# A change to a kernel

A Trainium2 kernel in Tile for eight cores. Each change is traced through the code before it is run; then its result is given, and at the end why.

## The inputs

From the reference program:

~~~python
kernel_name = 'mk_perceiver_d1_seqx_r4_3a2d67'
~~~

The reference program's inputs, by name, type and shape, before any split over the cores:

~~~text
x: bfloat16 [64, 64, 256]
ctx_1024: bfloat16 [64, 256, 256]
L0_xattn_Wq: bfloat16 [256, 256]
L0_xattn_bq: bfloat16 [256]
L0_xattn_Wk: bfloat16 [256, 256]
L0_xattn_bk: bfloat16 [256]
L0_xattn_Wv: bfloat16 [256, 256]
L0_xattn_bv: bfloat16 [256]
L0_xattn_Wo: bfloat16 [256, 256]
L0_xattn_bo: bfloat16 [256]
L0_attn_w_qkv: bfloat16 [256, 768]
L0_attn_b_qkv: bfloat16 [768]
L0_attn_w_out: bfloat16 [256, 256]
L0_attn_b_out: bfloat16 [256]
L0_ffn_w_gate: bfloat16 [1024, 256]
L0_ffn_w_up: bfloat16 [1024, 256]
L0_ffn_w_down: bfloat16 [256, 1024]
~~~

## The kernel

This version passes the check below.

~~~python
from contextlib import ExitStack
from concourse import mybir, bass
import concourse.tile as tile
from concourse.libnrt import PhysicalAddress
from concourse.masks import make_identity
from concourse.replica_groups import get_dma_mask_from_physical, logical_to_physical_core_id
BF = mybir.dt.bfloat16
F16 = mybir.dt.float16
F32 = mybir.dt.float32
AF = mybir.ActivationFunctionType
OP = mybir.AluOpType
AX = mybir.AxisListType
PSUM = bass.MemoryType.PSUM
MAGIC = 1536.0
NEG = -1.0e38
EPS = 1e-5
SAFE_LO, SAFE_HI = 2.0**-60, 2.0**60
CORES = [list(range(8))]
WARM = 8
DEFAULT = {"zk": "D", "fyi": "D", "obv": "D", "fyc": "D", "fmx": "D", "h": "D", "fs": "D", "qd": "D", "kT": "D", "va": "A", "ox": "D", "yT": "D", "lnev": "D", "sqd": "D", "skd": "D", "svd": "A", "o2": "D", "wabs": "A", "wev": "D", "hi": "D"}
ORDER = """
idn warm dcon bipe pk00 lnst0 dcon2 lnrs0 lnxn0 bidv pcon lnpt0 lnev0 pk01 q00 kT01 kT00@A qd00@A q10 qd10 pv00
va00 pv01 bip s011 s001 e001 va01@D bid pv10 pk11 pk10 pv11 lnst1 va10 kT10 e011 pv21 kT11@A lnrs1 lnxn1 s000
s101 pk21 va21@D e000 va11@D e101 kT21@A wabs@D pk31 lnpt1 lnev1 kT31 s010 s100 wg1o wps wpt e010 pv30 q01 wg1
va30@D e100 qd01 wg1w q11 pk30 kT30 qd11 s110 e110 s111 e111 po00 po10 xb0 po01 po11 nx0 nx1 s310 e310 s300
wtern tx0 pv31 ox0 tx1 ox1 e300 pk20 kT20 s301 s311 va31 xb1 pw0 xb2 e301 wg2o pw1 wtp x10 st0 x11 po30 e311 rs0
st1 rs1 wev@A x1b0 s201 s210 po31 x1b1 e201 pv20 e210 xn0 pt0 nx3 tx3 va20 s200 xn1 yT0 s211 e200 pt1 ox3 pw3
sq0 sk0 wg2 e211 xb3 skd0@A yT1 sq1 x13 po20 po21 st3 sqd1@A sqd0 rs3 zs00 xn3 nx2 zs01 pt3 sk1 yT3 ze01 x1b3
skd1 ze00 tx2 sv0 svd0 sq3 zk01@Q zs11 zs10 ox2 pw2 ze11 ze10 sk3 zk00 skd3@A sqd3 p20 sv1 x12 zk11@Q st2 n20
zs31 zk10 rs2 zs30 xn2 svd1 ze30 sv3 t20 svd3 p21 pt2 o20 ze31 n21 w20 t21 yT2@A zk30@Q zk31@Q x20 sk2 fst0 fyc0
fya0 sv2 o21@A sq2 p23 n23 skd2@A wg2w w21 frs0 fsc0 fyi0 sqd2@A zs21 svd2 zs20 t23 ze21 x1b2 o23@A ze20 zk21@Q
x21 fpt0 fyT0 w23 fst1 gu00 x23 fyc1@A zk20 fst3 fya1 p22 gu01 fmx0@Q sg00 n22 t22 frs1 up00 fsc1 fyi1 fpt1 fyc3
fya3 frs3 fyT1 o22@A w22 fsc3 fmx1@Q sg01 up01 h00@Q fyi3@A x22 fst2 gu11 sg11 up11 fpt3 fyc2 h01@Q gu10 sg10
fyT3 gu30 fya2 am0 up10 frs2 fsc2 fyi2@A fmx3@Q sg30 up30 gu31 h11@Q fm0 hi0 fs0@Q sg31 open up31 fmx2@Q fpt2
fyT2 ph0 gu20 sg20 h10 hT0 py0 am1 fm1 h30@Q fin0 h31@Q am3 snd0 out0 gu21 up20 h20@Q hi1@A ck ph1 sg21 up21 fm3
hT1 h21 hi3@A am2 fs3@Q fm2 ph3 fs1@Q hi2 cka py1 hT3 cks ph2 py3 fin1 fs2 ckw ckp snd1 out1 hT2 py2 fin3 snd3
out3 ckf fin2 snd2 out2
"""
def input_shard_spec():
    a = ("core_a", "core_b", "hbm")
    return {
        "x": (a, None, None),
        "ctx_1024": (a, None, None),
        "L0_ffn_w_gate": (a, None),
        "L0_ffn_w_up": (a, None),
        "L0_ffn_w_down": (None, a),
    }
def kernel(tc, ins, outs):
    nc = tc.nc
    with (
        tc.tile_pool(name="cst", bufs=1) as cst,
        tc.tile_pool(name="big", bufs=1) as big,
        tc.tile_pool(name="wk", bufs=1) as wk,
        tc.tile_pool(name="psS", bufs=2, space=PSUM) as psS,
        tc.tile_pool(name="psM", bufs=4, space=PSUM) as psM,
    ):
        nc.scalar.preload_act_table_set("exp_and_others")
        x_sb = cst.tile([128, 4, 256], BF, name="x_sb")
        cT = cst.tile([128, 2, 2048], BF, name="cT")
        wT = cst.tile([128, 4, 2, 256], BF, name="wT")
        wqkv = cst.tile([128, 2, 768], BF, name="wqkv")
        wout = cst.tile([128, 2, 256], BF, name="wout")
        brow = cst.tile([4, 128], BF, name="brow")
        brow2 = cst.tile([8, 128], BF, name="brow2")
        bo_b = cst.tile([128, 2, 256], BF, name="bo_b")
        wgu = cst.tile([128, 2, 256], BF, name="wgu")
        wdn = cst.tile([128, 2, 128], BF, name="wdn")
        def rows(ap):
            return ap.rearrange("(c p) f -> p c f", p=128)
        cv = ins["ctx_1024"][:, :, :].rearrange("b t f -> (b t) f")
        xv = rows(ins["x"][:, :, :].rearrange("b t f -> (b t) f"))
        ld = nc.sync.dma_start
        def ldw(i):
            n = ["Wq", "Wk", "Wv", "Wo"][i]
            nc.sync.dma_start_transpose(out=wT[:, i], in_=ins["L0_xattn_" + n][:, :])
        def ldc(g):
            nc.sync.dma_start_transpose(out=cT[:, :, 512 * g : 512 * g + 512], in_=cv[512 * g : 512 * g + 512, :])
        lda = nc.scalar.dma_start
        ld(out=x_sb[:, 0:2], in_=xv[:, 0:2])
        def ldb(dst, n):
            lda(out=dst, in_=ins[n][:].rearrange("(c p) -> c p", p=128))
        ldb(brow[0:2, :], "L0_xattn_bq")
        ldb(brow[2:4, :], "L0_xattn_bk")
        lda(out=x_sb[:, 2:4], in_=xv[:, 2:4])
        ldb(brow2[0:2, :], "L0_xattn_bv")
        ldb(brow2[2:8, :], "L0_attn_b_qkv")
        ldw(1)
        ldc(0)
        ldw(0)
        ldw(2)
        ldc(1)
        ld(out=wgu[:, 0], in_=ins["L0_ffn_w_gate"][:, :])
        ld(out=wgu[:, 1], in_=ins["L0_ffn_w_up"][:, :])
        ld(out=wdn[:], in_=rows(ins["L0_ffn_w_down"][:, :]))
        ldc(2)
        ldw(3)
        ldc(3)
        for i, n in enumerate(["L0_xattn_bo", "L0_attn_b_out"]):
            ld(out=bo_b[:, i], in_=ins[n][:].unsqueeze(0).to_broadcast([128, 256]))
        ld(out=wqkv[:], in_=rows(ins["L0_attn_w_qkv"][:, :]))
        ld(out=wout[:], in_=rows(ins["L0_attn_w_out"][:, :]))
        mhalf = cst.tile([128, 4], F32, name="mhalf")
        nc.vector.memset(mhalf[:], -0.5)
        junk_in = cst.tile([128, 512], BF, name="junk_in")
        nc.vector.memset(junk_in[:], 1.0)
        wsum = cst.tile([128, 4], F32, name="wsum")
        nc.vector.memset(wsum[:], 0.0)
        ident = cst.tile([128, 128], BF, name="ident")
        ones = cst.tile([128, 128], F32, name="ones")
        magic = cst.tile([128, 1], F32, name="magic")
        nmagic = cst.tile([128, 1], F32, name="nmagic")
        expo = cst.tile([128, 2], F32, name="expo")
        onee = cst.tile([128, 2], F32, name="onee")
        wneg = cst.tile([128, 4], F32, name="wneg")
        ident16 = cst.tile([128, 128], F16, name="ident16")
        mask8 = cst.tile([128, 8], F32, name="mask8")
        mask2 = cst.tile([128, 2], F32, name="mask2")
        vaug = big.tile([128, 16, 16, 17], BF, name="vaug")
        vaug2 = big.tile([128, 4, 16, 2, 17], BF, name="vaug2")
        cmask = cst.tile([128, 8, 64], BF, name="cmask")
        bias = cst.tile([128, 12], F32, name="bias")
        bmask = cst.tile([128, 4, 2], F32, name="bmask")
        BQ, BK, BV, BQ2, BK2, BV2 = 0, 2, 4, 6, 8, 10
        xnT = big.tile([128, 2, 512], BF, name="xnT")
        qbd = big.tile([128, 2, 2, 512], BF, name="qbd")
        kT = big.tile([128, 2, 2048], BF, name="kT")
        rec_all = big.tile([128, 16, 8], F32, name="rec_all")
        xb = big.tile([128, 4, 256], F32, name="xb")
        x1 = big.tile([128, 4, 256], F32, name="x1")
        x1b = big.tile([128, 4, 256], F32, name="x1b")
        x2 = big.tile([128, 4, 256], F32, name="x2")
        every = big.tile([128, 8, 4, 256], BF, name="every")
        mine = every[:, 0]
        wmean = cst.tile([128, 4], F32, name="wmean")
        wall = big.tile([128, 8, 6, 128], BF, name="wall")
        wparts = cst.tile([128, 8, 4], F32, name="wparts")
        wv3 = [wgu[:, 0], wgu[:, 1], wdn[:].rearrange("p c f -> p (c f)")]
        ov = outs[0][:, :, :].rearrange("b t f -> (b t) f").rearrange("(r c p) f -> p r c f", p=128, c=4)
        ops, T = {}, {}
        def op(*names):
            def deco(fn):
                for n in names:
                    key, idx = n if isinstance(n, tuple) else (n, ())
                    ops[key + "".join(map(str, idx))] = (fn, idx)
                return fn
            return deco
        def each(key, *dims):
            out = [()]
            for d in dims:
                out = [o + (k,) for o in out for k in range(d)]
            return [(key, o) for o in out]
        def psum(shape, key, dt=F32):
            T[key] = psM.tile(shape, dt, name="m" + key, tag="m")
            return T[key]
        def copy(eng, out, in_):
            if eng == "A":
                nc.scalar.copy(out, in_)
            else:
                nc.vector.tensor_copy(out, in_)
        def add_bias(eng, out, in_, col):
            if eng == "A":
                nc.scalar.activation(out, in_, AF.Identity, bias=bias[:, col : col + 1])
            else:
                nc.vector.tensor_scalar(out, in_, bias[:, col : col + 1], None, op0=OP.add)
        def q_blocks(eng, dst, src, col):
            for h in range(2):
                if eng == "A":
                    c = col if col < 2 else col - 4
                    nc.scalar.activation(
                        dst[:, h], src, AF.Identity, bias=bmask[:, c, h : h + 1], scale=mask2[:, h : h + 1]
                    )
                else:
                    nc.vector.tensor_scalar(
                        dst[:, h], src, bias[:, col : col + 1], mask2[:, h : h + 1], op0=OP.add, op1=OP.mult
                    )
        def wtile(shape, key, dt=BF, **kw):
            T[key] = wk.tile(shape, dt, name=key, **kw)
            return T[key]
        @op("idn")
        def _(e):
            make_identity(nc, ident[:])
        @op("dcon")
        def _(e):
            nc.vector.tensor_reduce(mask8[:], ident[:].rearrange("p (h e) -> p h e", e=16), axis=AX.X, op=OP.add)
            nc.vector.tensor_reduce(mask2[:], mask8[:].rearrange("p (j h) -> p h j", h=2), axis=AX.X, op=OP.add)
        @op("dcon2")
        def _(e):
            nc.vector.memset(ones[:], 1.0)
            for i in range(2):
                nc.vector.memset(expo[:, i : i + 1], (-0.5, 0.5)[i])
                nc.vector.memset(onee[:, i : i + 1], (1.0, EPS * EPS)[i])
            nc.vector.memset(magic[:], MAGIC)
            nc.vector.memset(nmagic[:], -MAGIC)
            nc.vector.tensor_copy(ident16[:], ident[:])
            nc.vector.memset(vaug[:, :, :, 16:17], 1.0)
        @op("pcon")
        def _(e):
            nc.gpsimd.memset(vaug2[:], 0.0)
            for b in range(2):
                nc.gpsimd.memset(vaug2[64 * b : 64 * b + 64, :, :, b, 16:17], 1.0)
            nc.gpsimd.memset(cmask[:], 1.0)
            for b in range(2):
                nc.gpsimd.affine_select(
                    out=cmask[64 * b : 64 * b + 64],
                    in_=cmask[64 * b : 64 * b + 64],
                    compare_op=OP.is_ge,
                    fill=0.0,
                    base=0,
                    pattern=[[0, 8], [1, 64]],
                    channel_multiplier=-1,
                )
        @op("warm")
        def _(e):
            junk_ps = psS.tile([128, 512], F32, name="junk_ps", tag="S")
            for _ in range(WARM):
                nc.tensor.matmul(junk_ps[:], ident[:], junk_in[:], start=True, stop=True)
        @op(*each("lnst", 2))
        def _(e, h):
            st, mv = wtile([128, 2, 6], f"lst{h}", F32), wtile([128, 2, 2], f"lmv{h}", F32)
            for i in range(2):
                nc.vector.bn_stats(st[:, i], x_sb[:, 2 * h + i])
            for i in range(2):
                nc.vector.bn_aggr(mv[:, i], st[:, i])
            nc.vector.tensor_scalar(wtile([128, 2], f"lve{h}", F32)[:], mv[:, :, 1], EPS, None, op0=OP.add)
        @op(*each("lnrs", 2))
        def _(e, h):
            nc.gpsimd.tensor_tensor(wtile([128, 2], f"lrs{h}", F32)[:], T[f"lve{h}"][:], mhalf[:, 0:2], op=OP.pow)
        def normal(dst, src, mv, rs):
            nc.vector.tensor_scalar(dst, src, mv, rs, op0=OP.subtract, op1=OP.mult)
        @op(*each("lnxn", 2))
        def _(e, h):
            xn = wtile([128, 2, 256], f"lxn{h}")
            for i in range(2):
                normal(xn[:, i], x_sb[:, 2 * h + i], T[f"lmv{h}"][:, i, 0:1], T[f"lrs{h}"][:, i : i + 1])
        @op(*each("lnpt", 2))
        def _(e, h):
            pt = psum([128, 2, 256], f"lpt{h}", BF)
            for i in range(2):
                for c in range(2):
                    nc.tensor.transpose(
                        pt[:, c, i * 128 : i * 128 + 128], T[f"lxn{h}"][:, i, c * 128 : c * 128 + 128], ident[:]
                    )
        @op(*each("lnev", 2))
        def _(e, h):
            copy(e, xnT[:, :, h * 256 : h * 256 + 256], T[f"lpt{h}"][:])
            if h == 1:
                nc.vector.tensor_scalar(wparts[:, 0], xnT[:, 0, 256:260], 0.0, None, op0=OP.mult)
        @op("bipe")
        def _(e):
            nc.tensor.transpose(psum([128, 4], "bi", BF)[:], brow[:], ident[0:4, 0:4])
        def masked_bias(i, c):
            nc.vector.tensor_tensor(
                bmask[:, 2 * i : 2 * i + 2],
                bias[:, c : c + 2].unsqueeze(2).to_broadcast([128, 2, 2]),
                mask2[:].unsqueeze(1).to_broadcast([128, 2, 2]),
                op=OP.mult,
            )
        @op("bidv")
        def _(e):
            nc.vector.tensor_copy(bias[:, 0:4], T["bi"][:])
            masked_bias(0, BQ)
        @op("bip")
        def _(e):
            nc.tensor.transpose(psum([128, 8], "bi2", BF)[:], brow2[:], ident[0:8, 0:8])
        @op("bid")
        def _(e):
            nc.vector.tensor_copy(bias[:, 4:12], T["bi2"][:])
            masked_bias(1, BQ2)
        @op(*each("xb", 4))
        def _(e, g):
            nc.gpsimd.tensor_tensor(xb[:, g], x_sb[:, g], bo_b[:, 0], op=OP.add)
        @op(*each("q", 2, 2))
        def _(e, hg, h):
            pq = psum([128, 256], f"q{hg}{h}")
            for ic in range(2):
                nc.tensor.matmul(
                    pq[:],
                    wT[:, 0, ic, hg * 128 : hg * 128 + 128],
                    xnT[:, ic, h * 256 : h * 256 + 256],
                    start=ic == 0,
                    stop=ic == 1,
                )
        @op(*each("qd", 2, 2))
        def _(e, hg, h):
            q_blocks(e, qbd[:, hg, :, h * 256 : h * 256 + 256], T[f"q{hg}{h}"][:], BQ + hg)
        @op(*each("pk", 4, 2))
        def _(e, g, hg):
            pk = psum([128, 512], f"pk{g}{hg}")
            for ic in range(2):
                nc.tensor.matmul(
                    pk[:],
                    wT[:, 1, ic, hg * 128 : hg * 128 + 128],
                    cT[:, ic, g * 512 : g * 512 + 512],
                    start=ic == 0,
                    stop=ic == 1,
                )
        @op(*each("kT", 4, 2))
        def _(e, g, hg):
            add_bias(e, kT[:, hg, g * 512 : g * 512 + 512], T[f"pk{g}{hg}"][:], BK + hg)
        @op(*each("pv", 4, 2))
        def _(e, g, b):
            pv = psum([128, 2, 256], f"pv{g}{b}")
            for kc in range(2):
                for ic in range(2):
                    c = 4 * g + 2 * b + kc
                    nc.tensor.matmul(
                        pv[:, kc], cT[:, ic, c * 128 : c * 128 + 128], wT[:, 2, ic], start=ic == 0, stop=ic == 1
                    )
        @op(*each("va", 4, 2))
        def _(e, g, b):
            c0 = 4 * g + 2 * b
            copy(e, vaug[:, c0 : c0 + 2, :, 0:16], T[f"pv{g}{b}"][:].rearrange("p k (h e) -> p k h e", e=16))
        @op(*each("s", 4, 2, 2))
        def _(e, g, b, jp):
            bb = 2 * g + b
            s = T[f"s{g}{b}{jp}"] = psS.tile([128, 2, 2, 2, 2, 64], F32, name="s", tag="S")
            for kc in range(2):
                for hg in range(2):
                    for jj in range(2):
                        r = 64 * jp + 32 * jj
                        nc.tensor.matmul(
                            s[:, jj, kc, hg],
                            kT[r : r + 32, hg, bb * 256 + kc * 128 : bb * 256 + kc * 128 + 128],
                            qbd[r : r + 32, hg, :, bb * 64 : bb * 64 + 64],
                            start=True,
                            stop=True,
                            tile_position=(r, 0),
                        )
        @op(*each("e", 4, 2, 2))
        def _(e, g, b, jp):
            ex = wtile([128, 2, 2, 2, 2, 64], f"e{g}{b}{jp}")
            nc.scalar.activation(ex[:], T[f"s{g}{b}{jp}"][:], AF.Exp, scale=0.25)
        @op(*each("po", 4, 2))
        def _(e, g, b):
            if b == 0:
                psum([128, 2, 8, 17], f"po{g}")
            for i in range(8):
                for kc in range(2):
                    for hg in range(2):
                        nc.tensor.matmul(
                            T[f"po{g}"][64 * hg : 64 * hg + 64, b, i],
                            T[f"e{g}{b}{i // 4}"][:, (i // 2) % 2, kc, hg, i % 2],
                            vaug[:, 4 * g + 2 * b + kc, 8 * hg + i],
                            start=kc == 0,
                            stop=kc == 1,
                        )
        def normalize(v, slot, key):
            on = wtile([128, 2, 8, 16], key)
            nc.vector.reciprocal(rec_all[:, slot : slot + 2], v[:, :, :, 16])
            nc.vector.tensor_tensor(
                on[:],
                v[:, :, :, 0:16],
                rec_all[:, slot : slot + 2].unsqueeze(3).to_broadcast([128, 2, 8, 16]),
                op=OP.mult,
            )
        def out_T(key, on):
            pt = psum([128, 2, 128], key, BF)
            for b in range(2):
                nc.tensor.transpose(pt[:, b], on[:, b].rearrange("p i e -> p (i e)"), ident[:])
        def out_T2(e, key, pt, col):
            oT = wtile([128, 2, 128], key)
            if e == "A":
                for hg in range(2):
                    nc.scalar.activation(
                        oT[:, hg].rearrange("p (b q) -> p b q", b=2),
                        pt[:, :, 64 * hg : 64 * hg + 64],
                        AF.Identity,
                        bias=bias[:, col + hg : col + hg + 1],
                    )
            else:
                nc.vector.tensor_tensor(
                    oT[:].rearrange("p h (b q) -> p h b q", b=2),
                    pt[:].rearrange("p b (h q) -> p h b q", h=2),
                    bias[:, col : col + 2].unsqueeze(2).unsqueeze(3).to_broadcast([128, 2, 2, 64]),
                    op=OP.add,
                )
        def out_proj(key, oT, W):
            pw = psum([128, 256], key)
            for hg in range(2):
                nc.tensor.matmul(pw[:], oT[:, hg], W[:, hg], start=hg == 0, stop=hg == 1)
        @op(*each("nx", 4))
        def _(e, g):
            normalize(T[f"po{g}"][:], 2 * g, f"on{g}")
        @op(*each("tx", 4))
        def _(e, g):
            out_T(f"tx{g}", T[f"on{g}"])
        @op(*each("ox", 4))
        def _(e, g):
            out_T2(e, f"oT{g}", T[f"tx{g}"], BV)
        @op(*each("pw", 4))
        def _(e, g):
            out_proj(f"pw{g}", T[f"oT{g}"], wT[:, 3])
        @op(*each("x1", 4))
        def _(e, g):
            nc.vector.tensor_tensor(x1[:, g], T[f"pw{g}"][:], xb[:, g], op=OP.add)
        @op(*each("x1b", 4))
        def _(e, g):
            nc.gpsimd.tensor_tensor(x1b[:, g], x1[:, g], bo_b[:, 1], op=OP.add)
        @op(*each("st", 4))
        def _(e, t):
            st, mv, ve = (wtile([128, k], f"b{n}{t}", F32) for n, k in (("st", 6), ("mv", 2), ("ve", 1)))
            nc.vector.bn_stats(st[:], x1[:, t])
            nc.vector.bn_aggr(mv[:], st[:])
            nc.vector.tensor_scalar(ve[:], mv[:, 1:2], EPS, None, op0=OP.add)
        @op(*each("rs", 4))
        def _(e, t):
            nc.gpsimd.tensor_tensor(wtile([128, 1], f"brs{t}", F32)[:], T[f"bve{t}"][:], mhalf[:, 0:1], op=OP.pow)
        @op(*each("xn", 4))
        def _(e, t):
            normal(wtile([128, 256], f"xn{t}")[:], x1[:, t], T[f"bmv{t}"][:, 0:1], T[f"brs{t}"][:])
        @op(*each("pt", 4))
        def _(e, t):
            pt = psum([128, 2, 128], f"pt{t}", BF)
            for c in range(2):
                nc.tensor.transpose(pt[:, c], T[f"xn{t}"][:, c * 128 : c * 128 + 128], ident[:])
        @op(*each("yT", 4))
        def _(e, t):
            copy(e, wtile([128, 2, 128], f"yT{t}")[:], T[f"pt{t}"][:])
        def proj(key, t, c0):
            p = psum([128, 2, 128], key)
            for hg in range(2):
                c = c0 + hg * 128
                for ic in range(2):
                    nc.tensor.matmul(
                        p[:, hg], wqkv[:, ic, c : c + 128], T[f"yT{t}"][:, ic], start=ic == 0, stop=ic == 1
                    )
        @op(*each("sq", 4))
        def _(e, t):
            proj(f"sq{t}", t, 0)
        @op(*each("sk", 4))
        def _(e, t):
            proj(f"sk{t}", t, 256)
        @op(*each("sqd", 4))
        def _(e, t):
            qb, src = wtile([128, 2, 2, 128], f"qb{t}"), T[f"sq{t}"]
            for h in range(2):
                if e == "A":
                    for hg in range(2):
                        nc.scalar.activation(
                            qb[:, hg, h],
                            src[:, hg],
                            AF.Identity,
                            bias=bmask[:, 2 + hg, h : h + 1],
                            scale=mask2[:, h : h + 1],
                        )
                else:
                    nc.vector.scalar_tensor_tensor(
                        qb[:, :, h],
                        src[:],
                        mask2[:, h : h + 1],
                        bmask[:, 2:4, h : h + 1].to_broadcast([128, 2, 128]),
                        op0=OP.mult,
                        op1=OP.add,
                    )
        @op(*each("skd", 4))
        def _(e, t):
            k2, src = wtile([128, 2, 128], f"k2{t}"), T[f"sk{t}"]
            if e == "A":
                for hg in range(2):
                    add_bias("A", k2[:, hg], src[:, hg], BK2 + hg)
            else:
                nc.vector.tensor_tensor(
                    k2[:], src[:], bias[:, BK2 : BK2 + 2].unsqueeze(2).to_broadcast([128, 2, 128]), op=OP.add
                )
        @op(*each("sv", 4))
        def _(e, t):
            pv = psum([128, 256], f"sv{t}")
            for ic in range(2):
                nc.tensor.matmul(pv[:], T[f"yT{t}"][:, ic], wqkv[:, ic, 512:768], start=ic == 0, stop=ic == 1)
        @op(*each("svd", 4))
        def _(e, t):
            for b in range(2):
                r = slice(64 * b, 64 * b + 64)
                copy(e, vaug2[r, t, :, b, 0:16], T[f"sv{t}"][r].rearrange("p (h e) -> p h e", e=16))
        @op(*each("zs", 4, 2))
        def _(e, t, jp):
            full = psS.tile([128, 2, 512], F32, name="zs", tag="S")
            s = T[f"zs{t}{jp}"] = full[:, :, 0:256].rearrange("p j (a h q) -> p j a h q", a=2, h=2)
            for hg in range(2):
                for b in range(2):
                    for jj in range(2):
                        r = 64 * jp + 32 * jj
                        nc.tensor.matmul(
                            s[64 * b : 64 * b + 64, jj, hg],
                            T[f"k2{t}"][r : r + 32, hg, 64 * b : 64 * b + 64],
                            T[f"qb{t}"][r : r + 32, hg, :, 64 * b : 64 * b + 64],
                            start=True,
                            stop=True,
                            tile_position=(r, 64 * b),
                        )
        @op(*each("ze", 4, 2))
        def _(e, t, jp):
            ex = wtile([128, 2, 2, 2, 64], f"zu{t}{jp}")
            nc.scalar.activation(ex[:], T[f"zs{t}{jp}"], AF.Exp, scale=0.25)
        @op(*each("zk", 4, 2))
        def _(e, t, jp):
            (nc.gpsimd if e == "Q" else nc.vector).tensor_tensor(
                wtile([128, 2, 2, 2, 64], f"ze{t}{jp}")[:].rearrange("p j a h q -> p (j a h q)"),
                T[f"zu{t}{jp}"][:].rearrange("p j a h q -> p (j a h q)"),
                cmask[:].rearrange("p h q -> p (h q)"),
                op=OP.mult,
            )
        @op(*each("p2", 4))
        def _(e, t):
            po = psum([128, 8, 2, 17], f"p2{t}")
            for i in range(8):
                for hg in range(2):
                    nc.tensor.matmul(
                        po[64 * hg : 64 * hg + 64, i],
                        T[f"ze{t}{i // 4}"][:, (i // 2) % 2, hg, i % 2],
                        vaug2[:, t, 8 * hg + i],
                        start=True,
                        stop=True,
                    )
        @op(*each("n2", 4))
        def _(e, t):
            normalize(T[f"p2{t}"][:].rearrange("p i b e -> p b i e"), 8 + 2 * t, f"on2{t}")
        @op(*each("t2", 4))
        def _(e, t):
            out_T(f"t2{t}", T[f"on2{t}"])
        @op(*each("o2", 4))
        def _(e, t):
            out_T2(e, f"oT2{t}", T[f"t2{t}"], BV2)
        @op(*each("w2", 4))
        def _(e, t):
            out_proj(f"w2{t}", T[f"oT2{t}"], wout)
        @op(*each("x2", 4))
        def _(e, t):
            nc.vector.tensor_tensor(x2[:, t], T[f"w2{t}"][:], x1b[:, t], op=OP.add)
        @op("wabs")
        def _(e):
            for i, v in enumerate(wv3):
                if e == "A":
                    junk = wtile([128, 256], f"junk{i}")
                    nc.scalar.activation(junk[:], v, AF.Abs, accum_out=wsum[:, i : i + 1])
                else:
                    nc.vector.tensor_reduce(
                        wsum[:, i : i + 1], v, axis=AX.X, op=OP.add, apply_absolute_value=True
                    )
        @op("wps")
        def _(e):
            nc.tensor.matmul(psum([128, 4], "wps")[:], ones[:], wsum[:], start=True, stop=True)
        @op("wpt")
        def _(e):
            nc.vector.tensor_copy(wtile([128, 4], "wpart", F32)[:], T["wps"][:])
        stack = ExitStack()
        held = {}
        def open_cc(outs_, n):
            held["cc"] = stack.enter_context(tc.collective(replica_groups=CORES, shared_outs=outs_, sems=n))
        @op("wg1o")
        def _(e):
            open_cc([wparts[:]], 1)
        @op("wg1")
        def _(e):
            cc = held["cc"]
            held["inc"] = cc.remote_dma_broadcast_einops(
                wparts[:], T["wpart"][:], remote_sem=cc.sems[0], repeat="R p c -> S p R c"
            )
        @op("wg1w")
        def _(e):
            held["cc"].wait_inc(held["cc"].sems[0], held["inc"], acquire=[wparts[:]])
            stack.close()
        @op("wtern")
        def _(e):
            winv = wtile([128, 4], "winv", F32)
            nc.vector.tensor_reduce(wmean[:], wparts[:].rearrange("p r c -> p c r"), axis=AX.X, op=OP.add)
            nc.vector.tensor_scalar(wmean[:], wmean[:], 1.0 / 262144.0, EPS, op0=OP.mult, op1=OP.max)
            nc.vector.reciprocal(winv[:], wmean[:])
            nc.gpsimd.tensor_scalar(wneg[:, 0:2], wmean[:, 0:2], -1.0, 1.0, op0=OP.mult, op1=OP.mult)
            nc.gpsimd.tensor_scalar(wneg[:, 2:3], winv[:, 1:2], -1.0, 1.0, op0=OP.mult, op1=OP.mult)
            tern, tr = wtile([128, 6, 128], "tern", F16), wtile([128, 6, 128], "tr", F16)
            for i, v in enumerate(wv3):
                nc.vector.tensor_scalar(
                    tr[:, 2 * i : 2 * i + 2].rearrange("p c f -> p (c f)"),
                    v,
                    winv[:, i : i + 1],
                    MAGIC,
                    op0=OP.mult,
                    op1=OP.add,
                )
            nc.vector.tensor_scalar(tern[:], tr[:], MAGIC - 1.0, MAGIC + 1.0, op0=OP.max, op1=OP.min)
        @op("wtp")
        def _(e):
            pt6 = psum([128, 6, 128], "wtp", F16)
            for k in range(6):
                nc.tensor.transpose(pt6[:, k], T["tern"][:, k], ident16[:])
        @op("wev")
        def _(e):
            wm = wtile([128, 6, 128], "wmine")
            if e == "A":
                nc.scalar.activation(wm[:], T["wtp"][:], AF.Identity, bias=nmagic[:])
            else:
                nc.vector.tensor_scalar(wm[:], T["wtp"][:], MAGIC, None, op0=OP.subtract)
        @op("wg2o")
        def _(e):
            open_cc([wall[:]], 1)
        @op("wg2")
        def _(e):
            cc = held["cc"]
            held["inc"] = cc.remote_dma_broadcast_einops(
                wall[:], T["wmine"][:], remote_sem=cc.sems[0], repeat="R p k c -> S p R k c"
            )
        @op("wg2w")
        def _(e):
            held["cc"].wait_inc(held["cc"].sems[0], held["inc"], acquire=[wall[:]])
            stack.close()
        @op(*each("fst", 4))
        def _(e, t):
            st, mv, ve = (wtile([128, k], f"c{n}{t}", F32) for n, k in (("st", 6), ("mv", 2), ("ve", 2)))
            wtile([128, 10], f"mx{t}", F32)
            nc.vector.bn_stats(st[:], x2[:, t])
            nc.vector.bn_aggr(mv[:], st[:])
            nc.vector.scalar_tensor_tensor(
                ve[:], mv[:, 1:2].to_broadcast([128, 2]), EPS, onee[:], op0=OP.add, op1=OP.mult
            )
        @op(*each("frs", 4))
        def _(e, t):
            nc.gpsimd.tensor_tensor(wtile([128, 2], f"crs{t}", F32)[:], T[f"cve{t}"][:], expo[:], op=OP.pow)
        @op(*each("fyc", 4))
        def _(e, t):
            yc = wtile([128, 256], f"yc{t}", F32)
            if e == "A":
                nc.scalar.activation(yc[:], x2[:, t], AF.Identity, bias=T[f"cmv{t}"][:, 0:1], scale=-1.0)
            else:
                nc.vector.tensor_scalar(
                    yc[:], x2[:, t], T[f"cmv{t}"][:, 0:1], -1.0, op0=OP.subtract, op1=OP.mult
                )
        @op(*each("fya", 4))
        def _(e, t):
            nc.vector.tensor_reduce(
                T[f"mx{t}"][:, 0:1], T[f"yc{t}"][:], axis=AX.X, op=OP.max, apply_absolute_value=True
            )
        @op(*each("fsc", 4))
        def _(e, t):
            mx, rs = T[f"mx{t}"], T[f"crs{t}"]
            nc.vector.tensor_scalar(mx[:, 0:1], mx[:, 0:1], rs[:, 1:2], -1.0 / 127.0, op0=OP.max, op1=OP.mult)
            nc.vector.reciprocal(mx[:, 1:2], mx[:, 0:1])
        @op(*each("fyi", 4))
        def _(e, t):
            yi, yc, sc = wtile([128, 256], f"yi{t}", F16), T[f"yc{t}"], T[f"mx{t}"][:, 1:2]
            if e == "A":
                nc.scalar.activation(yi[:], yc[:], AF.Identity, bias=magic[:], scale=sc)
            else:
                nc.vector.tensor_scalar(yi[:], yc[:], sc, MAGIC, op0=OP.mult, op1=OP.add)
        @op(*each("fmx", 4))
        def _(e, t):
            mx, rs = T[f"mx{t}"], T[f"crs{t}"]
            eng = nc.gpsimd if e == "Q" else nc.vector
            eng.tensor_scalar(mx[:, 2:4], wneg[:, 0:2], mx[:, 0:1], rs[:, 0:1], op0=OP.mult, op1=OP.mult)
            eng.tensor_scalar(mx[:, 7:8], rs[:, 1:2], mx[:, 1:2], wneg[:, 2:3], op0=OP.mult, op1=OP.mult)
        @op(*each("fpt", 4))
        def _(e, t):
            pt = psum([128, 2, 128], f"fpt{t}", F16)
            for c in range(2):
                nc.tensor.transpose(pt[:, c], T[f"yi{t}"][:, c * 128 : c * 128 + 128], ident16[:])
        @op(*each("fyT", 4))
        def _(e, t):
            nc.vector.tensor_scalar(
                wtile([128, 2, 128], f"fyT{t}")[:], T[f"fpt{t}"][:], MAGIC, 127.0, op0=OP.subtract, op1=OP.min
            )
        @op(*each("gu", 4, 2))
        def _(e, t, h):
            p = T[f"gu{t}{h}"] = psS.tile([128, 2, 512], F32, name="gu", tag="S")
            for m in range(2):
                for ic in range(2):
                    nc.tensor.matmul(
                        p[:, m],
                        T[f"fyT{t}"][:, ic],
                        wall[:, 4 * h : 4 * h + 4, 2 * m + ic],
                        start=ic == 0,
                        stop=ic == 1,
                    )
        @op(*each("sg", 4, 2))
        def _(e, t, h):
            sg = wtile([128, 512], f"sg{t}{h}", tag="sg", bufs=3)
            nc.scalar.activation(sg[:], T[f"gu{t}{h}"][:, 0], AF.Silu, scale=T[f"mx{t}"][:, 2:3])
        @op(*each("up", 4, 2))
        def _(e, t, h):
            nc.scalar.copy(wtile([128, 512], f"up{t}{h}", tag="up", bufs=3)[:], T[f"gu{t}{h}"][:, 1])
        @op(*each("h", 4, 2))
        def _(e, t, h):
            if f"h{t}" not in T:
                wtile([128, 1024], f"h{t}")
            (nc.gpsimd if e == "Q" else nc.vector).tensor_tensor(
                T[f"h{t}"][:, h * 512 : h * 512 + 512], T[f"up{t}{h}"][:], T[f"sg{t}{h}"][:], op=OP.mult
            )
        @op(*each("am", 4))
        def _(e, t):
            nc.vector.tensor_reduce(
                T[f"mx{t}"][:, 8:9], T[f"h{t}"][:], axis=AX.X, op=OP.max, apply_absolute_value=True
            )
        @op(*each("fm", 4))
        def _(e, t):
            mx = T[f"mx{t}"]
            nc.vector.tensor_scalar(mx[:, 4:5], mx[:, 8:9], mx[:, 7:8], 1.0 / 127.0, op0=OP.max, op1=OP.mult)
            nc.vector.reciprocal(mx[:, 5:6], mx[:, 4:5])
        @op(*each("hi", 4))
        def _(e, t):
            hi, h, sc = wtile([128, 1024], f"hi{t}", F16, tag="hi", bufs=2), T[f"h{t}"], T[f"mx{t}"][:, 5:6]
            if e == "A":
                nc.scalar.activation(hi[:], h[:], AF.Identity, bias=magic[:], scale=sc)
            else:
                nc.vector.tensor_scalar(hi[:], h[:], sc, MAGIC, op0=OP.mult, op1=OP.add)
        @op(*each("ph", 4))
        def _(e, t):
            pth = psum([128, 8, 128], f"ph{t}", F16)
            for c in range(8):
                nc.tensor.transpose(pth[:, c], T[f"hi{t}"][:, c * 128 : c * 128 + 128], ident16[:])
        @op(*each("hT", 4))
        def _(e, t):
            hT = wtile([128, 8, 128], f"hT{t}", tag="hT", bufs=2)
            nc.vector.tensor_scalar(hT[:], T[f"ph{t}"][:], MAGIC, 127.0, op0=OP.subtract, op1=OP.min)
        @op(*each("py", 4))
        def _(e, t):
            py = psum([128, 256], f"py{t}")
            for c in range(8):
                nc.tensor.matmul(
                    py[:],
                    T[f"hT{t}"][:, c],
                    wall[:, c, 4:6].rearrange("p k c -> p (k c)"),
                    start=c == 0,
                    stop=c == 7,
                )
        @op(*each("fs", 4))
        def _(e, t):
            mx = T[f"mx{t}"]
            (nc.gpsimd if e == "Q" else nc.vector).tensor_scalar(
                mx[:, 6:7], wmean[:, 2:3], mx[:, 4:5], mx[:, 3:4], op0=OP.mult, op1=OP.mult
            )
        @op(*each("fin", 4))
        def _(e, t):
            mx = T[f"mx{t}"]
            nc.vector.scalar_tensor_tensor(
                mine[:, t], T[f"py{t}"][:], mx[:, 6:7], x2[:, t], op0=OP.mult, op1=OP.add
            )
        PARTS = ((0, 4), (4, 8))
        counts = cst.tile([128, 8, 4], F32, name="counts")
        @op("open")
        def _(e):
            open_cc([every[:], counts[:]], 9)
        def send(t, barrier=False):
            cc = held["cc"]
            for arm in tc.SwitchCoreId([mybir.EngineType.Pool], n=128):
                rank = arm.logical % 8
                at = [
                    PhysicalAddress.from_phys(
                        logical_to_physical_core_id(arm.logical - rank + r, arm.node_id_4), node_id=arm.node_id_4
                    )
                    for r in range(8)
                ]
                masks = [get_dma_mask_from_physical(p.phys, at[0].phys) for p in at]
                if rank:
                    part = int(rank >= PARTS[1][0])
                    cc.remote_dma(
                        every[:, rank, t],
                        mine[:, t],
                        remote_sem=cc.sems[2 * t + part],
                        pid=at[0].pnc,
                        routing_id=at[0].rid,
                        dma_engine_mask=masks[rank],
                    )
                else:
                    if barrier:
                        cc.wait_entry_barrier(synchronizes=[every[:, 1:8]])
                    for i, (a, b) in enumerate(PARTS):
                        a = max(a, 1)
                        n = sum(m.bit_count() for m in masks[a:b])
                        cc.wait_inc(cc.sems[2 * t + i], n, acquire=[every[:, a:b, t]])
        def store(t):
            for arm in tc.SwitchCoreId([mybir.EngineType.SP], n=128):
                if arm.logical % 8 == 0:
                    for a, b in PARTS:
                        nc.sync.dma_start(out=ov[:, a:b, t], in_=every[:, a:b, t])
        @op(*each("snd", 4))
        def _(e, t):
            send(t)
        @op(*each("out", 4))
        def _(e, t):
            store(t)
        flag = cst.tile([128, 1], mybir.dt.int32, name="flag")
        @op("ck")
        def _(e):
            r = rec_all[:].rearrange("p a b -> p (a b)")
            cl, ok = wtile([128, 128], "ckc", F32), wtile([128, 128], "cko", F32)
            nc.gpsimd.tensor_scalar(cl[:], r, SAFE_LO, SAFE_HI, op0=OP.max, op1=OP.min)
            nc.gpsimd.tensor_tensor(ok[:], cl[:], r, op=OP.subtract)
        @op("cka")
        def _(e):
            n = wtile([128, 4], "ckn", F32)
            nc.vector.tensor_copy(n[:], wsum[:])
            nc.scalar.activation(wtile([128, 128], "ckj")[:], T["cko"][:], AF.Abs, accum_out=n[:, 0:1])
        @op("cks")
        def _(e):
            cc = held["cc"]
            held["n"] = cc.remote_dma_broadcast_einops(
                counts[:], T["ckn"][:], remote_sem=cc.sems[8], repeat="R p c -> S p R c"
            )
        @op("ckw")
        def _(e):
            held["cc"].wait_inc(held["cc"].sems[8], held["n"], acquire=[counts[:]])
        @op("ckp")
        def _(e):
            nc.tensor.matmul(psum([128, 8], "ckp")[:], ones[:], counts[:, :, 0], start=True, stop=True)
        @op("ckf")
        def _(e):
            n = wtile([128, 1], "cks", F32)
            nc.vector.tensor_reduce(n[:], T["ckp"][:], axis=AX.X, op=OP.add)
            nc.vector.tensor_scalar(flag[:], n[:], 0.0, None, op0=OP.is_le)
        ET = mybir.EngineType
        with tc.manual_schedule(engines={ET.PE, ET.Activation, ET.DVE, ET.Pool}), stack:
            for o in ORDER.split():
                key, _, eng = o.partition("@")
                fn, idx = ops[key]
                fn(eng or DEFAULT.get(key.rstrip("0123456789")), *idx)
        def run(*keys):
            for key in keys:
                fn, idx = ops[key]
                fn(DEFAULT.get(key.rstrip("0123456789")), *idx)
        def exp_rows(src, dst, tag):
            mx = wtile([128, 2], f"smx{tag}", F32)
            nc.vector.tensor_reduce(mx[:, 0:1], src, axis=AX.X, op=OP.max)
            nc.vector.tensor_scalar(mx[:, 1:2], mx[:, 0:1], -0.25, None, op0=OP.mult)
            nc.scalar.activation(dst, src, AF.Exp, bias=mx[:, 1:2], scale=0.25)
        def safe_cross(g, b, jp):
            bb = 2 * g + b
            ex = wtile([128, 2, 2, 2, 2, 64], f"e{g}{b}{jp}")
            for jj in range(2):
                r = 64 * jp + 32 * jj
                for hg in range(2):
                    qs = wtile([128, 2, 64], "qs")
                    nc.vector.tensor_copy(qs[:], qbd[:, hg, :, bb * 64 : bb * 64 + 64])
                    s = psS.tile([128, 256], F32, name="sx", tag="S")
                    nc.tensor.matmul(
                        s[:],
                        qs[r : r + 32].rearrange("p h q -> p (h q)"),
                        kT[r : r + 32, hg, bb * 256 : bb * 256 + 256],
                        start=True,
                        stop=True,
                        tile_position=(r, 0),
                    )
                    p = wtile([128, 256], "sp")
                    exp_rows(s[:], p[:], "x")
                    pt = psum([128, 2, 128], "sxt", BF)
                    for kc in range(2):
                        nc.tensor.transpose(pt[:, kc], p[:, kc * 128 : kc * 128 + 128], ident[:])
                    nc.vector.tensor_copy(ex[:, jj, :, hg].rearrange("p k h q -> p k (h q)"), pt[:])
        def safe_self(t, jp, cq):
            ex = wtile([128, 2, 2, 2, 64], f"ze{t}{jp}")
            for jj in range(2):
                r = 64 * jp + 32 * jj
                for hg in range(2):
                    p = wtile([128, 2, 64], "spz")
                    for b in range(2):
                        t0 = b * 64
                        qs = wtile([128, 2, 64], "qs")
                        nc.vector.tensor_copy(qs[:], T[f"qb{t}"][:, hg, :, t0 : t0 + 64])
                        s = psS.tile([128, 64], F32, name="sz", tag="S")
                        nc.tensor.matmul(
                            s[:],
                            qs[r : r + 32].rearrange("p h q -> p (h q)"),
                            T[f"k2{t}"][r : r + 32, hg, t0 : t0 + 64],
                            start=True,
                            stop=True,
                            tile_position=(r, 0),
                        )
                        m = wtile([128, 64], "szm", F32)
                        nc.vector.tensor_tensor(m[:], s[:], cq[:], op=OP.add)
                        exp_rows(m[:], p[:, b], "z")
                    pt = psum([128, 128], "szt", BF)
                    nc.tensor.transpose(pt[:], p[:].rearrange("p b k -> p (b k)"), ident[:])
                    nc.vector.tensor_copy(ex[:, jj, hg].rearrange("p h q -> p (h q)"), pt[:])
        safe = nc.values_load(flag[0:1, 0:1])
        with tc.If(safe < 1):
            cq = wtile([128, 64], "cq", F32)
            nc.gpsimd.memset(cq[:], 0.0)
            for h in range(2):
                nc.gpsimd.affine_select(
                    out=cq[64 * h : 64 * h + 64],
                    in_=cq[64 * h : 64 * h + 64],
                    compare_op=OP.is_ge,
                    fill=NEG,
                    base=0,
                    pattern=[[-1, 64]],
                    channel_multiplier=1,
                )
            for g in range(4):
                for b in range(2):
                    for jp in range(2):
                        safe_cross(g, b, jp)
                    run(f"po{g}{b}")
                run(f"nx{g}", f"tx{g}", f"ox{g}", f"pw{g}", f"x1{g}", f"x1b{g}", f"st{g}")
            for t in range(4):
                for k in ("rs", "xn", "pt", "yT", "sq", "sqd", "sk", "skd", "sv", "svd"):
                    run(f"{k}{t}")
                for jp in range(2):
                    safe_self(t, jp, cq)
                for k in ("p2", "n2", "t2", "o2", "w2", "x2"):
                    run(f"{k}{t}")
            for t in range(4):
                for k in ("fst", "frs", "fyc", "fya", "fsc", "fyi", "fmx", "fpt", "fyT"):
                    run(f"{k}{t}")
                for h in range(2):
                    run(f"gu{t}{h}", f"sg{t}{h}", f"up{t}{h}", f"h{t}{h}")
                for k in ("am", "fm", "hi", "ph", "hT", "py", "fs", "fin"):
                    run(f"{k}{t}")
            with tc.collective(replica_groups=CORES, shared_outs=[every[:]], sems=8) as cc:
                held["cc"] = cc
                for t in range(4):
                    send(t, barrier=t == 0)
                for arm in tc.SwitchCoreId([mybir.EngineType.SP], n=128):
                    if arm.logical % 8 == 0:
                        nc.sync.dma_start(
                            out=ov.rearrange("p r c f -> p (r c) f"), in_=every[:].rearrange("p r c f -> p (r c) f")
                        )
~~~

## The check

Each version is built for the chip and then run in the instruction-level simulator with its race detector on. The run must end, and the outputs must be finite and agree with the reference within bounds. A version can fail by a data race, a semaphore race, a deadlock, NaN or inf, wrong values, a read of memory that it has not written, or a refusal by the build. The simulator fills memory that was never written with NaN and refuses most reads of bytes that still belong to an earlier tile. Tile gives a tile its slot at its first write; tiles of one tag take their slots in the order in which the code first writes them, while other ready work may be reordered; a deadlock over slots is found when the kernel is built.

## Change 1, to the kernel above

~~~diff
--- before.py
+++ after.py
@@ -680,15 +680,22 @@
         @op(*each("h", 4, 2))
         def _(e, t, h):
             if f"h{t}" not in T:
-                wtile([128, 1024], f"h{t}")
+                wtile([128, 1152], f"h{t}")
             (nc.gpsimd if e == "Q" else nc.vector).tensor_tensor(
                 T[f"h{t}"][:, h * 512 : h * 512 + 512], T[f"up{t}{h}"][:], T[f"sg{t}{h}"][:], op=OP.mult
             )
+        last = [int(o[2:]) for o in ORDER.split() if o[:2] == "am"][-1]
         @op(*each("am", 4))
         def _(e, t):
-            nc.vector.tensor_reduce(
-                T[f"mx{t}"][:, 8:9], T[f"h{t}"][:], axis=AX.X, op=OP.max, apply_absolute_value=True
-            )
+            mx, h = T[f"mx{t}"], T[f"h{t}"]
+            if t == last:
+                f = wtile([128, 256], f"hf{t}")
+                nc.gpsimd.tensor_tensor(f[:], h[:, :256], h[:, 256:512], op=OP.abs_max)
+                nc.gpsimd.tensor_tensor(h[:, 1024:], f[:, :128], f[:, 128:], op=OP.abs_max)
+                h = h[:, 512:]
+            else:
+                h = h[:, :1024]
+            nc.vector.tensor_reduce(mx[:, 8:9], h, axis=AX.X, op=OP.max, apply_absolute_value=True)
         @op(*each("fm", 4))
         def _(e, t):
             mx = T[f"mx{t}"]
@@ -696,11 +703,11 @@
             nc.vector.reciprocal(mx[:, 5:6], mx[:, 4:5])
         @op(*each("hi", 4))
         def _(e, t):
-            hi, h, sc = wtile([128, 1024], f"hi{t}", F16, tag="hi", bufs=2), T[f"h{t}"], T[f"mx{t}"][:, 5:6]
+            hi, h, sc = wtile([128, 1024], f"hi{t}", F16, tag="hi", bufs=2), T[f"h{t}"][:, :1024], T[f"mx{t}"][:, 5:6]
             if e == "A":
-                nc.scalar.activation(hi[:], h[:], AF.Identity, bias=magic[:], scale=sc)
+                nc.scalar.activation(hi[:], h, AF.Identity, bias=magic[:], scale=sc)
             else:
-                nc.vector.tensor_scalar(hi[:], h[:], sc, MAGIC, op0=OP.mult, op1=OP.add)
+                nc.vector.tensor_scalar(hi[:], h, sc, MAGIC, op0=OP.mult, op1=OP.add)
         @op(*each("ph", 4))
         def _(e, t):
             pth = psum([128, 8, 128], f"ph{t}", F16)
@@ -709,7 +716,11 @@
         @op(*each("hT", 4))
         def _(e, t):
             hT = wtile([128, 8, 128], f"hT{t}", tag="hT", bufs=2)
-            nc.vector.tensor_scalar(hT[:], T[f"ph{t}"][:], MAGIC, 127.0, op0=OP.subtract, op1=OP.min)
+            n = 4 if t == last else 8
+            for c in range(0, 8, n):
+                nc.vector.tensor_scalar(
+                    hT[:, c : c + n], T[f"ph{t}"][:, c : c + n], MAGIC, 127.0, op0=OP.subtract, op1=OP.min
+                )
         @op(*each("py", 4))
         def _(e, t):
             py = psum([128, 256], f"py{t}")
~~~

### Trace

1. The diff, hunk by hunk.
 - `h`: the tile `h{t}` grows from `[128, 1024]` to `[128, 1152]` BF. Its writes stay in columns 0 to 1023.
 - `last` is parsed from `ORDER` at trace time.
 - `am`: for `t == last` a new tile `hf{t}` of `[128, 256]` BF, two Pool `abs_max` instructions, and a reduce over `h[:, 512:]`. Other t reduce over `h[:, :1024]`.
 - `hi`: the input becomes the AP `T[f"h{t}"][:, :1024]`, and the `[:]` is dropped.
 - `hT`: for `last`, two DVE instructions of four chunks each instead of one of eight, reading the PSUM tile `ph{t}` and writing tag `hT` (bufs=2).

2. Value of `last`. The tokens beginning with `am` in `ORDER` are, in order, `am0`, `am1`, `am3`, `am2`. No other token starts with those letters. `int(o[2:])` gives 0, 1, 3, 2, so `last` is 2. None carries an `@` suffix, so `int` succeeds. The name is defined before any op body runs, and both `am` and `hT` close over it.

3. SBUF space in bytes per partition, with each tile rounded up to 32.
 - `cst`: the ten input tiles 21504, `junk_in` 1024, `ident` 256, `ones` 512, `ident16` 256, `cmask` 1024, twelve small tiles 384, `bias` 64, `wparts` and `counts` 256. Total 25280.
 - `big`: `vaug` 8704, `vaug2` 4352, `xnT` 2048, `qbd` 4096, `kT` 8192, `rec_all` 512, four f32 residuals 16384, `every` 16384, `wall` 12288. Total 72960.
 - `wk`: `lxn` 2048, sixteen `e` 32768, `on`/`oT`/`xn`/`yT` 8192, `qb` 4096, `k2` 2048, `zu` and `ze` 16384, `on2`/`oT2` 4096, `junk` 1536, `tern`/`tr`/`wmine` 4608, `yc` 4096, `yi`/`fyT` 4096, `sg`/`up` 6144, `h` 8192, `hi` 4096, `hT` 4096, the check tiles 1280, the safe-path tiles 1536, and small statistics 1792. Total 111104.
 - The old sum is 209344. Growth is 4 x 256 for `h` plus 512 for `hf2`, or 1536, giving 210880. The Trainium skill on SBUF gives 224 KiB less 16 KiB of descriptor scratch, or 212992. The new total fits with about 2,000 to spare.

4. Does the folded reduce cover every column once? `f[j]` for j in 0..255 is the larger magnitude of `h[j]` and `h[j+256]`, so it covers columns 0 to 511. The second fold writes 128 values, each from `f[j]` and `f[j+128]`, into `h[:, 1024:]`, which is columns 1024 to 1151. The reduce over `h[:, 512:]` takes 640 columns: 512 to 1023 direct, and 1024 to 1151 folded. Every original magnitude is represented. A maximum of bf16 magnitudes is one of the inputs, so storing it in bf16 rounds nothing. `mx[:, 8:9]` is unchanged in value.

5. Who writes the bytes before they are read? For t = 2, `h20@Q` writes columns 0 to 511 on Pool and `h21` writes 512 to 1023 on DVE; both precede `am2` in `ORDER`. The first fold reads only `h20`'s half. `f` is fully written (256) before the second fold reads both halves. Columns 1024 to 1151 are written by the second fold before the DVE reduce. For t = 0, 1, 3 the tail is never written, but `h = h[:, :1024]` and the slice in `hi` keep it unread. No NaN can come from there.

6. Could the two Pool instructions race, since consecutive Pool instructions are not a barrier between cores? The Trainium skill on GPSIMD limits that hazard to reads of partitions a different core wrote. Here all operands span the same 128 partitions with no shift, so core k reads only its own 16. The `f` and `h` accesses are also tile accesses whose read-after-write dependency is tracked. The DVE reduce gets a semaphore on the second fold by the same tracking. `hi2` on DVE reads columns 0 to 1023, which the fold does not write.

7. Does Pool order create a cycle? Around the place, `ORDER` runs `h20@Q`, `hi1@A`, `ck`, then `h21`, `hi3@A`, `am2`, `fs3@Q`. Pool executes `snd0` before `h20`; on rank 0 that wait needs only the other cores' sends for t = 0. The folds need `h20`, which is earlier on Pool. `am2` on DVE waits for Pool's second fold. Between `h20` and the fold, Pool has only `ck`, whose input `rec_all` was finished by `n22`. `fs3` needs `fm3`, which precedes `am2` on DVE. `snd1` comes after. No backward edge appears.

8. Are the new operands legal? All Pool operands are SBUF, so the ban on PSUM does not bite. They are bf16 with a unit step, starting at byte offsets 0, 512, 256 and 2048, all even. The Trainium skill does not say whether `abs_max` is accepted for a two-tensor Pool instruction; no printed line refuses it. The reduce is a maximum, with no low-precision sum. `hi` now passes `h`, an AP, without `[:]`, in both branches.

9. The split `hT2`. `ph2` is 8 x 128 F16, 2048 bytes, exactly one bank. Could the first half read the bank while PE still transposes chunks 4 to 7? All eight transposes precede `hT2` in program order, and any pair of engines on one bank of a tensor is serialized, so both DVE instructions follow all eight. The halves are c = 0 and c = 4, writing 0..3 and 4..7 of one `hT` slot. `py2` chunk c depends on the half it reads, and it writes another bank. The slot came from `hT1`, whose reader `py1` precedes it.

10. The safe path. `run("am2")` again takes the branch and creates `hf2` anew in its single slot after the earlier readers. `h2` is reused from `T` and rewritten in both halves first. `hT2` splits the same way. Nothing is stale.

11. Weighing. The riskiest new access is the DVE reduce over the Pool-written tail of `h2`, closed by its range matching the second fold exactly and by the tracked dependency. The remaining doubt is the builder's acceptance of `abs_max` on Pool. The forecast is a pass.

Verdict before the run: it passes the check (chance of passing: 77 in 100).

### Result

The version was refused by the build.

~~~text
AssertionError: tensor_tensor on nc.gpsimd: abs_max with in0 dt.bfloat16, in1 dt.bfloat16 and out dt.bfloat16 has no Pool-engine datapath: with a floating-point out the Pool engine runs only pow, or add, subtract and mult on floating-point inputs (neuron-cc: NCC_IBIR766 "the Pool engine only supports pow/add/subtract/mult for float TensorTensor", or NCC_IXCG966 / NCC_IXCG083 when in0 is a 32- or 64-bit integer); use nc.vector.tensor_tensor
~~~

## Why change 1 failed

Another version passed the same check. Against the failing version:

~~~diff
--- before.py
+++ after.py
@@ -680,22 +680,16 @@
         @op(*each("h", 4, 2))
         def _(e, t, h):
             if f"h{t}" not in T:
-                wtile([128, 1152], f"h{t}")
+                wtile([128, 1024], f"h{t}")
             (nc.gpsimd if e == "Q" else nc.vector).tensor_tensor(
                 T[f"h{t}"][:, h * 512 : h * 512 + 512], T[f"up{t}{h}"][:], T[f"sg{t}{h}"][:], op=OP.mult
             )
         last = [int(o[2:]) for o in ORDER.split() if o[:2] == "am"][-1]
         @op(*each("am", 4))
         def _(e, t):
-            mx, h = T[f"mx{t}"], T[f"h{t}"]
-            if t == last:
-                f = wtile([128, 256], f"hf{t}")
-                nc.gpsimd.tensor_tensor(f[:], h[:, :256], h[:, 256:512], op=OP.abs_max)
-                nc.gpsimd.tensor_tensor(h[:, 1024:], f[:, :128], f[:, 128:], op=OP.abs_max)
-                h = h[:, 512:]
-            else:
-                h = h[:, :1024]
-            nc.vector.tensor_reduce(mx[:, 8:9], h, axis=AX.X, op=OP.max, apply_absolute_value=True)
+            nc.vector.tensor_reduce(
+                T[f"mx{t}"][:, 8:9], T[f"h{t}"][:], axis=AX.X, op=OP.max, apply_absolute_value=True
+            )
         @op(*each("fm", 4))
         def _(e, t):
             mx = T[f"mx{t}"]
@@ -703,11 +697,11 @@
             nc.vector.reciprocal(mx[:, 5:6], mx[:, 4:5])
         @op(*each("hi", 4))
         def _(e, t):
-            hi, h, sc = wtile([128, 1024], f"hi{t}", F16, tag="hi", bufs=2), T[f"h{t}"][:, :1024], T[f"mx{t}"][:, 5:6]
+            hi, h, sc = wtile([128, 1024], f"hi{t}", F16, tag="hi", bufs=2), T[f"h{t}"], T[f"mx{t}"][:, 5:6]
             if e == "A":
-                nc.scalar.activation(hi[:], h, AF.Identity, bias=magic[:], scale=sc)
+                nc.scalar.activation(hi[:], h[:], AF.Identity, bias=magic[:], scale=sc)
             else:
-                nc.vector.tensor_scalar(hi[:], h, sc, MAGIC, op0=OP.mult, op1=OP.add)
+                nc.vector.tensor_scalar(hi[:], h[:], sc, MAGIC, op0=OP.mult, op1=OP.add)
         @op(*each("ph", 4))
         def _(e, t):
             pth = psum([128, 8, 128], f"ph{t}", F16)
~~~

The lines at fault are the two Pool instructions in `am`, reached only for t = 2, the value of `last`: `nc.gpsimd.tensor_tensor(f[:], h[:, :256], h[:, 256:512], op=OP.abs_max)` and the fold into `h[:, 1024:]`. `hf2` and `h2` are both `BF`, so each call has two bfloat16 inputs and a bfloat16 output, exactly the combination in the message. The message does not name which call; likely it is the first, since it is traced first.

The rule that decides the case comes from the message: with a floating-point out, the Pool engine's `tensor_tensor` runs only pow, or add, subtract and mult on floating-point inputs. `abs_max` is none of these, and the assertion fires while the kernel is built. No order of events, slot or semaphore is involved. The skill pages give no list of Pool operations for floating-point `tensor_tensor`; they mention only the exact 32-bit integer add as a special case.

The repair deletes both folds, the tile `hf2` and the 128 extra columns of `h{t}`, and returns `am` to one `nc.vector.tensor_reduce` over all 1024 columns for every t. That cures the fault, because no unsupported instruction remains, and it gives up the offload to Pool.

On a chip. The build refuses this version, so no program exists and nothing reaches a chip.

The trace in hindsight. Step 8 went wrong. It set down the right question and left it at "no printed line refuses it", so the operation was taken as accepted by Pool without being checked. Step 11 then kept only a "remaining doubt" and forecast a pass.

Printed evidence pointed the other way without proving it. Every `nc.gpsimd.tensor_tensor` in the passing kernel uses `OP.add`, `OP.subtract`, `OP.mult` or `OP.pow`, so `abs_max` was the first operation outside that set. The kernel's other absolute maxima are `nc.vector.tensor_reduce` with `apply_absolute_value=True`. The full list appears only in the message.

Step 7 is also inexact: it gives Pool a wait at `snd0` on rank 0. By default `cc.wait_inc` executes nothing and holds no engine; later accesses of the `acquire` buffers wait. Its finding of no backward edge does not depend on this. Step 3 counts 1536 bytes too many: it includes the three `junk` tiles, but `ORDER` runs `wabs@D`, and only the "A" branch creates them. The old sum is 207808 and the new one 209344, so about 3,500 bytes are left, and its finding that the tiles fit stands. The column cover of step 4 is right.

To carry over. When a change adds a floating-point `tensor_tensor` on Pool, check its operation against pow, add, subtract and mult before tracing its data flow. An operation that no Pool `tensor_tensor` of the passing kernel uses should stay an open build risk.
